# Rescheduling of the sort's rank, spread and column-bucket stages against the first projection loop, with the bucket sum in another PSUM bank

A Trainium2 kernel in raw Bass, reviewed for correctness before it was run.

## The reference

~~~python
import numpy as np
import jax
import jax.numpy as jnp
def _softmax(x, axis=-1):
    return jax.nn.softmax(x, axis=axis)
def _gelu(x):
    return jax.nn.gelu(x, approximate=True)
def _silu(x):
    return jax.nn.silu(x)
def _sigmoid(x):
    return jax.nn.sigmoid(x)
def _layernorm(x, axis=-1, eps=1e-05):
    m = jnp.mean(x, axis=axis, keepdims=True)
    v = jnp.var(x, axis=axis, keepdims=True)
    return (x - m) / jnp.sqrt(v + eps)
def _scatter_add(tgt, idx, src, axis=0):
    return tgt.at[idx].add(src)
def _segment_sum(src, seg, n):
    return jax.ops.segment_sum(src, seg, n)
kernel_name = 'mk_gps_d1_gnn_r32_65b0d6'
def setup_inputs(seed: int=0):
    np.random.seed(seed)
    _w = jnp.asarray
    def _rec_inputs():
        import jax
        import jax.numpy as jnp
        _gk = jax.random.key(seed)
        x = -0.0002117 + 1 * jax.random.normal(jax.random.fold_in(_gk, 1), (3125, 256), jnp.float32)
        _s = jax.random.randint(jax.random.fold_in(_gk, 2), (25000,), 0, 3125, jnp.int32)
        _d = jax.random.randint(jax.random.fold_in(_gk, 3), (25000,), 0, 3125, jnp.int32)
        _loop = jnp.arange(3125, dtype=jnp.int32)
        src = jnp.concatenate([_s, _d, _loop])
        dst = jnp.concatenate([_d, _s, _loop])
        _o = jnp.argsort(dst, stable=True)
        src = src[_o]
        dst = dst[_o]
        edge_weight = jax.random.uniform(jax.random.fold_in(_gk, 12), (53125,), jnp.float32, 0.0, 1)
        return (x, src, dst, edge_weight)
    x, src, dst, edge_weight = _rec_inputs()
    def _L0_gnn_setup():
        import jax, jax.numpy as jnp
        import numpy as np
        N_NODES = 3125
        N_EDGES = 100000
        D_IN = 256
        D_OUT = 256
        key = jax.random.key(seed)
        k1, k2, k3, k4, k5 = jax.random.split(key, 5)
        X = jax.random.normal(k1, (N_NODES, D_IN), dtype=jnp.float32)
        edge_row = jax.random.randint(k2, (N_EDGES,), 0, N_NODES, dtype=jnp.int32)
        edge_col = jax.random.randint(k3, (N_EDGES,), 0, N_NODES, dtype=jnp.int32)
        edge_val = jax.random.uniform(k4, (N_EDGES,), dtype=jnp.float32)
        W = jax.random.normal(k5, (D_OUT, D_IN), dtype=jnp.float32) * (6.0 / (D_IN + D_OUT)) ** 0.5
        b = jnp.zeros((D_OUT,), dtype=jnp.float32)
        return {'X': X, 'edge_row': edge_row, 'edge_col': edge_col, 'edge_val': edge_val, 'W': W, 'b': b}
    _L0_gnn_all = _L0_gnn_setup()
    _L0_gnn_in = {k: v for k, v in _L0_gnn_all.items() if k in ('W', 'b')}
    del _L0_gnn_all
    def _L0_mix_setup():
        import jax, jax.numpy as jnp
        import numpy as np
        N, F, C, H = (32, 128, 256, 8)
        D = C // H
        EPS_ATTN = 1e-06
        EPS_LN = 1e-05
        def layer_norm(x, g, b):
            mu = jnp.mean(x, axis=-1, keepdims=True)
            var = jnp.var(x, axis=-1, keepdims=True)
            return (x - mu) * jax.lax.rsqrt(var + EPS_LN) * g + b
        key = jax.random.key(seed)
        ks = jax.random.split(key, 8)
        s = 1.0 / np.sqrt(C)
        return {'x': jax.random.normal(ks[0], (N, F, C), jnp.float32), 'Wqkv': jax.random.uniform(ks[1], (3 * C, C), jnp.float32, -s, s), 'ln1_g': jnp.ones((C,), jnp.float32), 'ln1_b': jnp.zeros((C,), jnp.float32), 'W1': jax.random.uniform(ks[2], (C, C), jnp.float32, -s, s), 'b1': jax.random.uniform(ks[3], (C,), jnp.float32, -s, s), 'W2': jax.random.uniform(ks[4], (C, C), jnp.float32, -s, s), 'b2': jax.random.uniform(ks[5], (C,), jnp.float32, -s, s), 'ln2_g': jnp.ones((C,), jnp.float32), 'ln2_b': jnp.zeros((C,), jnp.float32)}
    _L0_mix_all = _L0_mix_setup()
    _L0_mix_in = {k: v for k, v in _L0_mix_all.items() if k in ('Wqkv', 'ln1_g', 'ln1_b', 'W1', 'b1', 'W2', 'b2', 'ln2_g', 'ln2_b')}
    del _L0_mix_all
    def _L0_ffn_setup():
        import math
        import jax, jax.numpy as jnp
        import numpy as np
        CAPACITY_FACTOR = 1.25
        TOP_K = 2
        LN_EPS = 1e-05
        def _layer_norm(x, gamma, beta):
            mu = jnp.mean(x, axis=-1, keepdims=True)
            var = jnp.var(x, axis=-1, keepdims=True)
            return (x - mu) * jax.lax.rsqrt(var + LN_EPS) * gamma + beta
        key = jax.random.key(seed)
        ks = jax.random.split(key, 4)
        B, S, D, F, E = (8, 128, 256, 512, 8)
        x = jax.random.normal(ks[0], (B, S, D), dtype=jnp.float32)
        Wr = jax.random.normal(ks[1], (D, E), dtype=jnp.float32) / np.sqrt(D)
        br = jnp.zeros((E,), jnp.float32)
        W1 = jax.random.normal(ks[2], (E, D, F), dtype=jnp.float32) / np.sqrt(D)
        b1 = jnp.zeros((E, F), jnp.float32)
        W2 = jax.random.normal(ks[3], (E, F, D), dtype=jnp.float32) / np.sqrt(F)
        b2 = jnp.zeros((E, D), jnp.float32)
        gamma = jnp.ones((D,), jnp.float32)
        beta = jnp.zeros((D,), jnp.float32)
        return {'x': x, 'Wr': Wr, 'br': br, 'W1': W1, 'b1': b1, 'W2': W2, 'b2': b2, 'gamma': gamma, 'beta': beta}
    _L0_ffn_all = _L0_ffn_setup()
    _L0_ffn_in = {k: v for k, v in _L0_ffn_all.items() if k in ('Wr', 'br', 'W1', 'b1', 'W2', 'b2', 'gamma', 'beta')}
    del _L0_ffn_all
    return {'x': x, 'src': src, 'dst': dst, 'edge_weight': edge_weight, 'L0_gnn_W': _L0_gnn_in['W'], 'L0_gnn_b': _L0_gnn_in['b'], 'L0_mix_Wqkv': _L0_mix_in['Wqkv'], 'L0_mix_ln1_g': _L0_mix_in['ln1_g'], 'L0_mix_ln1_b': _L0_mix_in['ln1_b'], 'L0_mix_W1': _L0_mix_in['W1'], 'L0_mix_b1': _L0_mix_in['b1'], 'L0_mix_W2': _L0_mix_in['W2'], 'L0_mix_b2': _L0_mix_in['b2'], 'L0_mix_ln2_g': _L0_mix_in['ln2_g'], 'L0_mix_ln2_b': _L0_mix_in['ln2_b'], 'L0_ffn_Wr': _L0_ffn_in['Wr'], 'L0_ffn_br': _L0_ffn_in['br'], 'L0_ffn_W1': _L0_ffn_in['W1'], 'L0_ffn_b1': _L0_ffn_in['b1'], 'L0_ffn_W2': _L0_ffn_in['W2'], 'L0_ffn_b2': _L0_ffn_in['b2'], 'L0_ffn_gamma': _L0_ffn_in['gamma'], 'L0_ffn_beta': _L0_ffn_in['beta']}
def reference(x, src, dst, edge_weight, L0_gnn_W, L0_gnn_b, L0_mix_Wqkv, L0_mix_ln1_g, L0_mix_ln1_b, L0_mix_W1, L0_mix_b1, L0_mix_W2, L0_mix_b2, L0_mix_ln2_g, L0_mix_ln2_b, L0_ffn_Wr, L0_ffn_br, L0_ffn_W1, L0_ffn_b1, L0_ffn_W2, L0_ffn_b2, L0_ffn_gamma, L0_ffn_beta):
    import jax
    import jax.numpy as jnp
    def _L0_gnn_ref(X, edge_row, edge_col, edge_val, W, b):
        import jax, jax.numpy as jnp
        import numpy as np
        N_NODES = 3125
        N_EDGES = 100000
        D_IN = 256
        D_OUT = 256
        msgs = edge_val[:, None] * X[edge_col]
        h = jax.ops.segment_sum(msgs, edge_row, num_segments=N_NODES)
        return h @ W.T + b
    def _L0_mix_ref(x, Wqkv, ln1_g, ln1_b, W1, b1, W2, b2, ln2_g, ln2_b):
        import jax, jax.numpy as jnp
        import numpy as np
        N, F, C, H = (32, 128, 256, 8)
        D = C // H
        EPS_ATTN = 1e-06
        EPS_LN = 1e-05
        def layer_norm(x, g, b):
            mu = jnp.mean(x, axis=-1, keepdims=True)
            var = jnp.var(x, axis=-1, keepdims=True)
            return (x - mu) * jax.lax.rsqrt(var + EPS_LN) * g + b
        n, f, c = x.shape
        qkv = jnp.einsum('nfc,oc->nfo', x, Wqkv)
        q, k, v = jnp.split(qkv, 3, axis=-1)
        q = q.reshape(n, f, H, D)
        k = k.reshape(n, f, H, D)
        v = v.reshape(n, f, H, D)
        q = jax.nn.elu(q) + 1.0
        k = jax.nn.elu(k) + 1.0
        kv = jnp.einsum('nshd,nshm->nhmd', k, v)
        ksum = jnp.sum(k, axis=1)
        z = 1.0 / (jnp.einsum('nlhd,nhd->nlh', q, ksum) + EPS_ATTN)
        t = jnp.einsum('nlhd,nhmd,nlh->nlhm', q, kv, z)
        t = t.reshape(n, f, c)
        x1 = layer_norm(t + x, ln1_g, ln1_b)
        h = jax.nn.gelu(jnp.einsum('nfc,oc->nfo', x1, W1) + b1, approximate=False)
        y = jnp.einsum('nfc,oc->nfo', h, W2) + b2
        return layer_norm(y + x1, ln2_g, ln2_b)
    def _L0_ffn_ref(x, Wr, br, W1, b1, W2, b2, gamma, beta):
        import math
        import jax, jax.numpy as jnp
        import numpy as np
        CAPACITY_FACTOR = 1.25
        TOP_K = 2
        LN_EPS = 1e-05
        def _layer_norm(x, gamma, beta):
            mu = jnp.mean(x, axis=-1, keepdims=True)
            var = jnp.var(x, axis=-1, keepdims=True)
            return (x - mu) * jax.lax.rsqrt(var + LN_EPS) * gamma + beta
        B, S, D = x.shape
        E = Wr.shape[1]
        N = B * S
        K = TOP_K
        logits = jnp.mean(x, axis=1) @ Wr + br
        routing_weights = jax.nn.softmax(logits, axis=-1)
        capacity = float(math.ceil(N * CAPACITY_FACTOR / E))
        expected_loads = routing_weights.sum(axis=0) * (N / B)
        scale = jnp.where(expected_loads > capacity, capacity / expected_loads, 1.0)
        routing_weights = jax.nn.softmax(routing_weights * scale, axis=-1)
        rw_tok = jnp.broadcast_to(routing_weights[:, None, :], (B, S, E)).reshape(N, E)
        top_w, top_i = jax.lax.top_k(rw_tok, K)
        top_w = jax.nn.softmax(top_w, axis=-1)
        xf = x.reshape(N, D)
        h = jax.nn.gelu(jnp.einsum('nd,edf->enf', xf, W1) + b1[:, None, :], approximate=False)
        y = jnp.einsum('enf,efd->end', h, W2) + b2[:, None, :]
        w_dense = jnp.zeros((N, E), x.dtype).at[jnp.arange(N)[:, None], top_i].add(top_w)
        out = jnp.einsum('ne,end->nd', w_dense, y).reshape(B, S, D)
        out = _layer_norm(out + x, gamma, beta)
        return out
    xn = _layernorm(x, axis=-1)
    x = x + _L0_gnn_ref(xn, src, dst, edge_weight, L0_gnn_W, L0_gnn_b) + _L0_mix_ref(xn[None], L0_mix_Wqkv, L0_mix_ln1_g, L0_mix_ln1_b, L0_mix_W1, L0_mix_b1, L0_mix_W2, L0_mix_b2, L0_mix_ln2_g, L0_mix_ln2_b)[0]
    x = x + _L0_ffn_ref(_layernorm(x, axis=-1)[None], L0_ffn_Wr, L0_ffn_br, L0_ffn_W1, L0_ffn_b1, L0_ffn_W2, L0_ffn_b2, L0_ffn_gamma, L0_ffn_beta)[0]
    return x
_drawn_inputs = setup_inputs
def setup_inputs(seed=0):
    import zlib
    import numpy as np
    out = dict(_drawn_inputs(seed))
    spreads = {'L0_gnn_b': (0.0, 0.362),
     'L0_mix_ln1_g': (1.0, 0.2),
     'L0_mix_ln1_b': (0.0, 0.374),
     'L0_mix_ln2_g': (1.0, 0.2),
     'L0_mix_ln2_b': (0.0, 0.389),
     'L0_ffn_br': (0.0, 0.1),
     'L0_ffn_b1': (0.0, 0.8),
     'L0_ffn_b2': (0.0, 0.702),
     'L0_ffn_gamma': (1.0, 0.2),
     'L0_ffn_beta': (0.0, 0.446)}
    factors = {'L0_mix_Wqkv': 8.0, 'L0_mix_b1': 24.791, 'L0_mix_b2': 7.294, 'L0_ffn_Wr': 8.0}
    for name, (base, spread) in spreads.items():
        noise = np.random.default_rng([zlib.crc32(name.encode()), seed]).standard_normal(out[name].shape)
        drawn = base * np.exp(spread * noise) if base else spread * noise
        out[name] = jnp.asarray(drawn.astype(out[name].dtype))
    for name, factor in factors.items():
        out[name] = (out[name] * factor).astype(out[name].dtype)
    return out
~~~

## The kernel before

This version passed the check below.

Parts that the change does not touch are left out, as marked.

~~~python
import concourse.bass as bass
from concourse import mybir
from contextlib import ExitStack, contextmanager
def gps_layer_program(nc, x, row, col, weight, gnn_wT, gnn_b, qkv_wT, ln1_g, ln1_b, mix_w1T, mix_b1,
                      mix_w2T, mix_b2, ln2_g, ln2_b, router_w, router_b, exp_w1, exp_b1, exp_w2, exp_b2,
                      ffn_g, ffn_b, out, xg_dram):
    f32, bf16, i32, u32 = mybir.dt.float32, mybir.dt.bfloat16, mybir.dt.int32, mybir.dt.uint32
    f32r = mybir.dt.float32r
    ALU, ACT, AX = mybir.AluOpType, mybir.ActivationFunctionType, mybir.AxisListType
    P = 128
    N, C = out.shape
    TILES = x.shape[0] // P
    PAIRS = TILES // 2
    LAST = N - (TILES - 1) * P
    H, HD = 8, C // 8
    HH = H // 2
    CC = C // P
    EPS_ATTN, EPS_LN = 1e-6, 1e-5
    NE, FF = exp_w1.shape[0], exp_w1.shape[2]
    FJ = FF // P
    TOPK = 2
    CAPACITY = float(-(-N * 5 // (4 * NE)))
    EK = row.shape[1]
    GC = 13
    NG = EK // GC
    LC = 64
    assert NG * GC == EK and NG % 4 == 0 and TILES + GC + (TILES * (P - 1)) // P <= LC
    GS = 4
    SETS = NG // GS
    CH = GS * GC
    QS4, CQ = SETS // 2, 2 * CH
    assert CQ <= P and CH <= P // 2 and QS4 * TILES <= 512 and 2 * SETS * TILES + 2 * TILES <= 512
    HAND = 6
    HANDS = 3
    RC = HANDS * HAND
    ROUNDS = 2 * PAIRS
    SA = 3
    GA = SA * GS
    COLS_A = -(-(GA * GC * P - TILES * (P - 1)) // P)
    COLS = EK + TILES - 1
    STEPS_A, STEPS_B = 2 * TILES, TILES
    WIDE_A, WIDE_B = GA * STEPS_A, (NG - GA) * STEPS_B
    BIDS = -(-COLS // RC)
    HANDS_A = COLS_A // HAND
    PER = HAND // 2
    PAIRS_A = HANDS_A * PER
    LATER = NG - GA
    assert GA % 4 == 0 and COLS_A % HAND == 0 and COLS % 2 == 0 and COLS <= 512
    assert WIDE_A // 2 <= 512 and WIDE_B <= 512
    VE = P + HH
    NH = TOPK * FJ
    BLK = 2 * P
    UPS = 4
    NBLK = N // BLK
    EARLY = PAIRS // 2
    RIDE, RIDERS = 6, 9
# ... lines 57 to 59 left out
    with ctx:
        def sb(name, shape, dt=f32):
            return scope.enter_context(nc.sbuf_tensor(name, shape, dt))
        def sem(name):
            return ctx.enter_context(nc.semaphore(name))
        scope = ctx
        X = sb("X", [P, TILES * C])
        XN = sb("XN", [P, TILES * C])
        XS = sb("XS", [P, 2, C])
        ST = sb("ST", [P, TILES * 6])
        MV = sb("MV", [P, TILES, 2])
        SD = sb("SD", [P, TILES])
        RS = sb("RS", [P, TILES])
        NM = sb("NM", [P, TILES])
        ROWC = sb("ROWC", [P, 5, C])
# ... lines 75 to 86 left out
        RW = sb("RW", [P, CC, NE])
        RB = sb("RB", [1, NE])
# ... lines 89 to 91 left out
        XT = sb("XT", [P, CC, 2, P])
        XGS = sb("XGS", [P, 2, 2, C])
        QKVW = sb("QKVW", [P, CC, 3 * C])
        GW = sb("GW", [P, CC, C])
        L1G = sb("L1G", [P, CC])
        L1B = sb("L1B", [P, CC])
        GNB = sb("GNB", [P, C])
# ... lines 99 to 103 left out
        BID = sb("BID", [1, BIDS, -(-RC // 4) * 4], i32)
        VX = sb("VX", [P, 2, CC, VE])
        ARENA = sb("ARENA", [P, 8464])
# ... lines 107 to 116 left out
        WIDE = WIDE_A + WIDE_B
        EBIGF, EE = arena(0, EK), arena(EK, 2, WIDE)
        LB, DCB = arena(EK + 2 * WIDE, WIDE), arena(EK + 3 * WIDE, WIDE)
        CMP, F01 = arena(EK + 4 * WIDE, 2, COLS), arena(EK + 4 * WIDE + 2 * COLS, 2, SETS, TILES)
        OIB, ASB, LHB = arena(0, 2, GC, P), arena(3328, 2, GC, P), arena(6656, 2, GC, LC)
        RING, SEL = arena(0, RC, C), arena(4608, 2 * HAND, P)
        SW, SLO = arena(6144, COLS), arena(6144 + COLS, COLS)
        SPI, SLI, SIX = (arena(6144 + k * COLS, COLS).bitcast(i32) for k in (2, 3, 4))
        assert EK + 4 * WIDE + 2 * COLS + 2 * SETS * TILES <= 8464 and 6144 + 5 * COLS <= 8464 and RC * C <= 4608
        scope = ctx.enter_context(ExitStack())
        EROW = sb("EROW", [P, EK], i32)
        ECOL = sb("ECOL", [P, EK], i32)
        EW = sb("EW", [P, EK])
        EBI = sb("EBI", [P, EK], i32)
        EBF = sb("EBF", [P, EK], bf16)
        LANE = sb("LANE", [P, EK])
        LCOL = sb("LCOL", [P, EK])
        EPC = sb("EPC", [P, EK])
        ECOLF, EROWF = LCOL, LANE
        SLOT = sb("SLOT", [P, EK])
        SLOTI = EBI
        TMPI = sb("TMPI", [P, EK], i32)
        JMAP = sb("JMAP", [P, NG])
        JPAIR = sb("JPAIR", [P, NG // 2])
        OH = sb("OH", [P, TILES, EK], bf16)
        MT = sb("MT", [P, SETS, TILES, GC], bf16)
        SELJ = sb("SELJ", [P, GS, P], bf16)
        PRD = sb("PRD", [P, 2, TILES, GC])
        LHA = sb("LHA", [P, 2, GC, LC])
        OIA = sb("OIA", [P, 2, GC, P])
        GSW = sb("GSW", [P, GA // 2 + 2, P])
        GSP = sb("GSP", [P, GA // 2 + 2, P])
        OJ = sb("OJ", [P, 2, COLS])
        sort_scope = scope
        scope = ctx.enter_context(ExitStack())
        CNT = sb("CNT", [P, QS4, TILES], bf16)
        TRI = sb("TRI", [P, 6, P], bf16)
        PLACE = sb("PLACE", [P, GS, GC])
        MKF = sb("MKF", [P, GC])
        MK = sb("MK", [P, GC], bf16)
# ... lines 157 to 159 left out
        TCH = sb("TCH", [P, SETS, TILES])
        LINC = sb("LINC", [P, SETS, TILES])
        LOFF = sb("LOFF", [P, SETS, TILES])
        LREL = sb("LREL", [P, SETS, TILES])
        S0 = sb("S0", [P, SETS, TILES])
        S0I = sb("S0I", [P, SETS, TILES], i32)
        TP = sb("TP", [P, SETS, TILES], bf16)
        DC = sb("DC", [P, SETS, TILES])
        DCA = sb("DCA", [P, SA, TILES])
        DD = sb("DD", [P, SETS - SA, TILES])
        L2 = sb("L2", [P, SA, 2, TILES])
        D2 = sb("D2", [P, SA, 2, TILES])
        CBF = sb("CBF", [P, 1, TILES])
        BW = sb("BW", [P, 1])
        NBI = sb("NBI", [P, 2, TILES], i32)
        NBF = sb("NBF", [P, 2, TILES])
        CBI = sb("CBI", [P, 2, TILES])
        CB = sb("CB", [P, 2, TILES])
        CBD = sb("CBD", [P, 2, TILES])
        CBP = sb("CBP", [P, 2])
        scope.close()
        scope = sort_scope
        ASA = sb("ASA", [P, 2, GC, P])
# ... lines 183 to 186 left out
        QT = sb("QT", [P, CC, TILES * P])
        NK = sb("NK", [P, 2, C])
        EXK = sb("EXK", [P, 2, C])
        KS = sb("KS", [P, 2, C])
        NQ = sb("NQ", [P, CC, 2 * P])
        QR = sb("QR", [P, CC, 2 * P])
        KR = sb("KR", [P, 2, C])
        EQ = sb("EQ", [P, CC, 2 * P])
        KVM = sb("KVM", [P, CC, VE])
        DEN = sb("DEN", [P, 2, H])
        RZ = sb("RZ", [P, 2, H])
        TX = sb("TX", [P, 2, C])
        TN = sb("TN", [P, 2, C])
# ... lines 200 to 204 left out
        HS = sb("HS", [P, CC, 2, P])
# ... lines 206 to 210 left out
        QH = sb("QH", [P, CC, (TILES - 1) * P + RIDERS * RIDE], f32r)
        QL = sb("QL", [P, CC, (TILES - 1) * P + RIDERS * RIDE], f32r)
        MEANR = sb("MEANR", [1, C])
        NMS = sb("NMS", [P, 1])
        MEAN = sb("MEAN", [P, CC])
        R = sb("R", [1, 12, NE])
        RI = sb("RI", [1, NE], u32)
        WB = sb("WB", [P, TOPK])
# ... lines 219 to 223 left out
        HF = sb("HF", [P, UPS, BLK + RIDE])
        Y = sb("Y", [P, 2, C])
        YN = sb("YN", [P, 2, C])
        YO = sb("YO", [P, 2, C])
# ... lines 228 to 237 left out
        HFH = [HFH0, sb("HFH1", [P, NH, BLK + RIDE], f32r)]
        HFL = [HFL0, sb("HFL1", [P, NH, BLK + RIDE], f32r)]
        ENDH = sb("ENDH", [P, NH, RIDERS * RIDE], f32r)
        ENDL = sb("ENDL", [P, NH, RIDERS * RIDE], f32r)
        bank = [ctx.enter_context(nc.psum_tensor(f"bank{n}", [P, 512], f32)) for n in range(8)]
# ... lines 243 to 364 left out
        WEIGHTS_IN = 16 * 12
        block = ctx.enter_context(nc.Block())
        def tile(t):
            return bass.ds(t * C, C)
        def toks(t, n=P):
            return bass.ds(t * P, n)
        X_PARTS = ((0, TILES // 2), (TILES // 2, TILES))
        BATCHES = ((0, 6), (6, 14), (14, 22), (22, TILES))
        AHEAD = 8
        EL_AFTER, LB_AFTER, ED_AFTER, BID_AFTER = (8, 8, 10), (9, 9, 11), (11, 13, 18), 20
        RANKS_PER_TILE = (2, 3)
        EARLY_RANKS = (GA + 4) // 2
        ROOT_AFTER = 7
        W_PS = (NG - 4) * GC
        assert P + W_PS <= 512
        B_PAIRS = 7
        B_FIRST = COLS // 2 - 12 - B_PAIRS * PAIRS
        def a_at(i):
            return PAIRS_A + (B_FIRST - PAIRS_A) * i // PAIRS
        assert all(a_at(i + 1) - a_at(i) >= 4 for i in range(PAIRS))
        def b_at(i):
            return B_FIRST + B_PAIRS * i
        TURNS = list(range(AHEAD)) + [TILES - 1] + list(range(AHEAD, TILES - 1))
# ... lines 388 to 396 left out
        def block_at(b):
            return b * BLK + RIDE * min(max(b - 1, 0), RIDERS)
        def turned_into(q, t):
            if t < TILES - 1:
# ... lines 401 to 424 left out
        PIECES = ((0, WIDE_A // 2), (WIDE_A // 2, WIDE_A), (WIDE_A, WIDE))
# ... lines 426 to 456 left out
        def _(sp):
# ... lines 458 to 486 left out
            for e in range(NE):
                sp.wait_ge(chunk_mm[0], PAIRS_A // 2 + 1 + (e + 1) * (RC // 2))
                sp.dma_start(FW1A[:, e, :, :], exp_w1[e, :, :].rearrange("(c p) f -> p c f", p=P)).then_inc(up_in, 16)
            sp.wait_ge(topi_ready, 1)
# ... lines 491 to 505 left out
        def _(pool):
# ... lines 507 to 544 left out
            chain.settle()
            pool.tensor_copy(iota_c[:, :], iota_i[:, :]).then_inc(pool_const, 1)
            def rank_table(n):
                pool.tensor_tensor(MT[:, n, :, :], TP[:, n, :].rearrange("p (b o) -> p b o", o=1).to_broadcast([P, TILES, GC]),
# ... lines 549 to 632 left out
        def _(act):
# ... lines 634 to 680 left out
            def lanes(G):
# ... lines 682 to 686 left out
                chain.link(ins)
                act.activation(into, into, ACT.Relu, scale=-1.0, bias=ones[:, 0:1]).then_inc(oi_ready[G % 4], 1)
            def evacuate(G):
                u = G % 2
# ... lines 691 to 701 left out
            for n in range(LATER):
                G = GA + n
# ... lines 704 to 742 left out
            def b_std(i, slots, m, var, sd):
                act.wait_ge(var, i + 1)
                act.activation(SD2[:, m, 0:len(slots)], MV2[:, m, 0:len(slots), 1], ACT.Sqrt, bias=eps_ln[:, 0:1]).then_inc(sd, 1)
            def b_normalise(i, slots):
                act.wait_ge(nm1, i + 1)
# ... lines 748 to 847 left out
        def _(dve):
            chain = Chain(dve, dve_step)
            V = nc.vector
# ... lines 851 to 879 left out
            for b in range(TILES):
                V.tensor_scalar(OH[:, b, :], EBF[:, :], iota[:, b:b + 1], None, ALU.is_equal).then_inc(oh_made, 1)
            def x_statistics(n):
                lo, hi = X_PARTS[n]
                dve.wait_ge(x_in[n], 16)
# ... lines 885 to 889 left out
            def x_scales(n):
# ... lines 891 to 894 left out
                V.scalar_tensor_tensor(out=NM[:, lo:hi], in0=MV[:, lo:hi, 0], scalar=-1.0, in1=RS[:, lo:hi],
                                       op0=ALU.mult, op1=ALU.mult).then_inc(rstd_ready, 1)
            x_statistics(0)
            dve.wait_ge(pool_const, 1)
            flat = lambda m: m[:, :, :].rearrange("p a b -> p (a b)")
# ... lines 900 to 902 left out
            chain.mark(V.tensor_copy(flat2(F01I), bank[4][:, 0:NQ01]))
            for part, rounding in ((0, 0.0), (1, float(P - 1))):
                chain.mark(V.tensor_scalar(NBF[:, part, :], bank[4][:, NQ01 + part * TILES:NQ01 + (part + 1) * TILES], rounding, None, ALU.add))
            chain.mark(V.tensor_scalar(BW[:, :], ident[:, 0:1], -float(TILES), 1.0, ALU.mult, ALU.add))
            chain.settle()
            x_scales(0)
            chain.mark(V.tensor_scalar(flat2(F01I), flat2(F01I), 7, None, ALU.arith_shift_right))
            chain.mark(V.tensor_copy(flat(NBI), flat(NBF)))
            chain.settle()
            chain.mark(V.tensor_copy(flat2(F01), flat2(F01I)))
            chain.mark(V.tensor_scalar(flat(NBI), flat(NBI), 7, None, ALU.arith_shift_right))
            chain.settle()
            F0, F1 = F01[:, 0, :, :].rearrange("p a b -> p (a b)"), F01[:, 1, :, :].rearrange("p a b -> p (a b)")
# ... lines 916 to 921 left out
            chain.mark(V.tensor_tensor(flat(LOFF), flat(LINC), flat(TCH), ALU.subtract))
            chain.mark(V.tensor_tensor_scan(flat(CBI), ones[:, 0:2 * TILES], flat(NBF), 0.0, ALU.mult, ALU.add))
            chain.settle()
            chain.mark(V.tensor_tensor(flat(CB), flat(CBI), flat(NBF), ALU.subtract))
# ... lines 926 to 931 left out
            chain.settle()
            chain.mark(V.tensor_copy(flat(S0I), flat(S0)))
            chain.mark(V.tensor_reduce(CBP[:, :], CBD[:, :, :], AX.X, ALU.add))
            chain.settle()
            for half, mask in ((0, P - 1), (1, (LC - 1) * P)):
                rows = flat(S0I)[half * P // 2:(half + 1) * P // 2, :]
                chain.mark(V.tensor_scalar(rows, rows, mask, None, ALU.bitwise_and))
            chain.settle()
            V.tensor_copy(flat(TP), flat(S0I)).then_inc(tp_ready, 1)
            whole_a = NBF[:, 0:1, :].to_broadcast([P, SA, TILES])
            chain.mark(V.tensor_tensor(CBF[:, 0, :], CB[:, 1, :], NBF[:, 0, :], ALU.subtract))
            chain.mark(V.tensor_tensor(DCA[:, :, :], CB[:, 0:1, :].to_broadcast([P, SA, TILES]), LREL[:, 0:SA, :], ALU.subtract))
            chain.mark(V.tensor_tensor(L2[:, :, 1, :], whole_a, LREL[:, 0:SA, :], ALU.add))
            chain.mark(V.tensor_copy(L2[:, :, 0, :], LOFF[:, 0:SA, :]))
            chain.settle()
            chain.mark(V.tensor_tensor(DC[:, :, :], CBF[:, :, :].to_broadcast([P, SETS, TILES]), LREL[:, :, :], ALU.subtract))
            chain.mark(V.tensor_tensor(L2[:, :, 1, :], L2[:, :, 1, :], LINC[:, 0:SA, :], ALU.min))
            chain.settle()
            chain.mark(V.tensor_tensor(D2[:, :, 0, 1:TILES], DCA[:, :, 1:TILES], DC[:, 0:SA, 0:TILES - 1], ALU.subtract))
            chain.mark(V.tensor_copy(D2[:, :, 0, 0:1], DCA[:, :, 0:1]))
            chain.mark(V.tensor_tensor(D2[:, :, 1, :], DC[:, 0:SA, :], DCA[:, :, :], ALU.subtract))
            chain.mark(V.tensor_tensor(DD[:, :, 1:TILES], DC[:, SA:SETS, 1:TILES], DC[:, SA:SETS, 0:TILES - 1], ALU.subtract))
            V.tensor_copy(DD[:, :, 0:1], DC[:, SA:SETS, 0:1]).then_inc(dd_ready, 1)
            for part in range(2):
                V.tensor_scalar(CMP[:, part, :], iota_c[:, :], CBP[:, part:part + 1], None, ALU.is_ge).then_inc(bid_cmp, 1)
            def group_columns():
                for k, (lo, hi) in enumerate(PIECES):
                    dve.wait_ge(lb_ready, k + 1)
                    dve.wait_ge(ed_done, k + 1)
                    V.scalar_tensor_tensor(out=DCB[:, lo:hi], in0=LB[:, lo:hi], scalar=local_p[:, 0:1],
                                           in1=piece_bank(1, k)[:, 0:hi - lo], op0=ALU.is_le, op1=ALU.mult).then_inc(ed_read, 1)
                dve.wait_ge(ed_read, len(PIECES))
                chain.mark(V.tensor_reduce(JMAP[:, 0:GA], DCB[:, 0:WIDE_A].rearrange("p (g b) -> p g b", b=STEPS_A), AX.X, ALU.add))
                chain.link(V.tensor_reduce(JMAP[:, GA:NG], DCB[:, WIDE_A:WIDE].rearrange("p (g b) -> p g b", b=STEPS_B), AX.X, ALU.add))
                chain.link(V.tensor_scalar(JMAP[:, :], JMAP[:, :], local_p[:, 0:1], None, ALU.add))
                for u in range(2):
                    of_u = JMAP[u * LC:(u + 1) * LC, :].rearrange("p (g u) -> p g u", u=2)[:, :, u]
                    chain.mark(V.tensor_copy(JPAIR[u * LC:(u + 1) * LC, :], of_u))
                chain.settle()
            def column_buckets():
                dve.wait_ge(bid_sum, 1)
                rounds = BIDS - 1
                whole = rounds * RC
                chain.link(V.tensor_scalar(BID[0:1, 0:rounds, 0:RC], bank[6][0:1, 0:whole].rearrange("p (r c) -> p r c", c=RC),
                                           -1.0, float(C), ALU.add, ALU.mult))
                V.tensor_scalar(BID[0:1, rounds, 0:COLS - whole], bank[6][0:1, whole:COLS],
                                -1.0, float(C), ALU.add, ALU.mult).then_inc(bid_ready, 1)
                dve.wait_ge(bid_ready, 1)
            def slot_rank(g):
                at = lambda s: bass.ds((2 * g + s) * GC, GC)
                so_far = chain.n
                for s in range(2):
                    dve.wait_ge(rank_done[s], g + 1)
                    if g:
                        dve.wait_ge(dve_step, so_far - 1 + s)
                    V.tensor_tensor(PRD[:, s, :, :], bank[4 + s][:, 0:TILES * GC].rearrange("p (b k) -> p b k", k=GC),
                                    OH[:, :, at(s)], ALU.mult).then_inc(rank_read[s], 1)
                for s in range(2):
                    dve.wait_ge(rank_read[s], g + 1)
                    chain.mark(V.tensor_reduce(SLOT[:, at(s)], PRD[:, s, :, :].rearrange("p b k -> p k b"), AX.X, ALU.add))
            def late_rank(q):
                n, G = EARLY_RANKS + q, 2 * EARLY_RANKS + q
                at = slice(G * GC, (G + 1) * GC)
                chain.settle()
                dve.wait_ge(rank_done[1], n + 1)
                V.tensor_tensor(PRD[:, G % 2, :, :], bank[5][:, 0:TILES * GC].rearrange("p (b k) -> p b k", k=GC),
                                OH[:, :, at], ALU.mult).then_inc(rank_read[1], 1)
                dve.wait_ge(rank_read[1], n + 1)
                chain.mark(V.tensor_reduce(SLOT[:, at], PRD[:, G % 2, :, :].rearrange("p b k -> p k b"), AX.X, ALU.add))
            def slots_of(lo, hi):
                at = slice(lo * GC, hi * GC)
                chain.settle()
                chain.link(V.tensor_copy(SLOTI[:, at], SLOT[:, at]))
                chain.mark(V.tensor_scalar(TMPI[:, at], SLOTI[:, at], 7, None, ALU.arith_shift_right))
                chain.mark(V.tensor_scalar(SLOTI[:, at], SLOTI[:, at], P - 1, None, ALU.bitwise_and))
                chain.settle()
                chain.mark(V.tensor_copy(LCOL[:, at], TMPI[:, at]))
# ... lines 1009 to 1030 left out
            def columns_of(G, j, lo, hi, earlier):
                dve.wait_ge(placed[j], earlier)
                V.tensor_scalar(OJ[:, j, lo:hi], iota_c[:, lo:hi], JPAIR[:, G // 2:G // 2 + 1], None, ALU.is_equal).then_inc(oj_ready[j], 1)
            def pair_columns(G):
                if G < GA:
# ... lines 1036 to 1040 left out
            def table(n, lo, hi):
                at = slice(lo, hi)
                dve.wait_ge(table_done, n)
                chain.mark(V.tensor_copy(SW[:, at], bank[6][:, at]))
                chain.link(V.tensor_copy(SPI[:, at], bank[7][:, at]))
                chain.mark(V.tensor_scalar(SLI[:, at], SPI[:, at], P - 1, None, ALU.bitwise_and))
                V.tensor_scalar(SIX[:, at], SPI[:, at], 7, None, ALU.arith_shift_right).then_inc(slots_ready, 1)
                chain.settle()
                chain.link(V.tensor_copy(SLO[:, at], SLI[:, at]))
            x_statistics(1)
            slot_rank(0)
            x_scales(1)
            for g in range(1, EARLY_RANKS):
                slot_rank(g)
            group_columns()
            column_buckets()
            chain.mark(V.tensor_copy(iota_ps, iota[:, :]))
            chain.mark(V.tensor_copy(ew_ps, EW[:, 0:W_PS]))
            dve.wait_ge(epc_ready, 1)
            slots_of(0, GA + 4)
            dve.wait_ge(lanes_ready, 1)
            for G in range(4):
                local_columns(G)
                edge_lanes(G)
                if G % 2 == 0:
# ... lines 1066 to 1076 left out
            edge_weights(GA)
            def targets(r, cols=RC):
                _, base = nc.values_load_multi_w_load_instructions(
                    BID[0:1, bass.ds(r, 1), 0:cols].rearrange("p a c -> p (a c)"), engines=[mybir.EngineType.DVE],
                    min_val=0, max_val=(TILES - 1) * C,
                    skip_runtime_bounds_check_because="BID counts the buckets whose first column is at or before the "
                    "column, less one: the first bucket starts at column 0, so it lies in 0 .. TILES - 1, times C")
                return base
# ... lines 1085 to 1089 left out
            def add(base, c):
# ... lines 1091 to 1093 left out
                if c:
                    dve.wait_ge(x_added, c)
                xt = X[:, bass.ds(base[c % RC], C)]
                V.tensor_tensor(xt, pair_bank(pair)[:, half * C:(half + 1) * C], xt, ALU.add).then_inc(x_added, 1)
            base = {}
            def columns(lo, hi):
                for c in range(2 * lo, 2 * hi):
                    t, k = divmod(c, HAND)
                    if c % RC == 0:
                        base[0] = targets(c // RC, min(RC, COLS - c))
                    add(base[0], c)
                    if c + 2 * HAND < (2 * PAIRS_A if hi <= PAIRS_A else COLS):
                        select(t + 2, k)
            def first_hands(t):
                for h in (t, t + 1):
                    for k in range(HAND):
                        select(h, k)
            table(1, 0, COLS_A)
            first_hands(0)
            dve.wait_ge(x_biased, TILES)
            for n in range(LATER):
                G = GA + n
                if n:
                    columns(upto(n - 1), upto(n))
                if n + 4 < LATER:
                    late_rank(n)
                if G % 4 == 3 and G + 1 < NG:
# ... lines 1121 to 1132 left out
            def a_feature(i, slots):
                m = len(slots)
                dve.wait_ge(ek_ready, i + 1)
                if i:
                    dve.wait_ge(kvacc_done, i)
                V.tensor_tensor(KS[:, 0:m, :], KR[:, 0:m, :], EXK[:, 0:m, :], ALU.add).then_inc(ks_ready, 1)
                n = len(slots) * P
                dve.wait_ge(eq_ready, i + 1)
                V.tensor_tensor(QT[:, :, toks(2 * i, n)], QR[:, :, 0:n], EQ[:, :, 0:n], ALU.add).then_inc(qt_ready, 1)
# ... lines 1142 to 1150 left out
            for c in range(CC):
                ins = V.tensor_tensor(KVM[:, c, :], bank[4][:, c * VE:(c + 1) * VE], hmask[:, :], ALU.mult)
                ins.then_inc(kvm_ready, 1)
            def links(steps, carried=False):
                for step in steps:
                    for op in step:
# ... lines 1157 to 1214 left out
            columns(p + 6, p + B_PAIRS)
            def b_step(i, earlier=None):
                p = b_at(i)
                columns(p, p + 2)
# ... lines 1219 to 1275 left out
            batch_rstd(3)
            dve.wait_ge(f_rstd, len(BATCHES))
            chain.link(V.tensor_reduce(NMS[:, :], NM[:, 0:TILES - 1], AX.X, ALU.add))
            V.tensor_tensor(NMS[0:LAST, :], NMS[0:LAST, :], NM[0:LAST, TILES - 1:TILES], ALU.add).then_inc(nm_summed, 1)
            low_parts(range(1, 4))
            dve.wait_ge(mean_done, 1)
            V.tensor_scalar(MEANR[:, :], bank[4][0:1, 0:C], 1.0 / N, None, ALU.mult).then_inc(mean_ready, 1)
            low_parts(range(4, 5))
            dve.wait_ge(mean_turned, 1)
# ... lines 1285 to 1288 left out
            chain.link(V.tensor_reduce(R[0:1, 1, 0:1], R[0:1, 0, :], AX.X, ALU.max))
            V.tensor_scalar(R[0:1, 10, :], R[0:1, 0, :], R[0:1, 1, 0:1], None, ALU.subtract).then_inc(r_shift, 1)
            def over_sum(dst, width, n):
                dve.wait_ge(r_exp, n)
# ... lines 1293 to 1301 left out
            V.max_index(RI[0:1, :], R[0:1, 8, :], R[0:1, 6, :]).then_inc(topi_ready, 1)
            V.tensor_scalar(R[0:1, 10, :], R[0:1, 8, :], R[0:1, 8, 0:1], None, ALU.subtract).then_inc(r_shift, 1)
            dve.wait_ge(topi_ready, 1)
            dve.wait_ge(up_in, 16 * (NE + 1))
# ... lines 1306 to 1315 left out
            chain.link(over_sum(R[0:1, 7, :], NE, 2))
            V.tensor_scalar(R[0:1, 10, 0:TOPK], R[0:1, 7, 0:TOPK], R[0:1, 7, 0:1], None, ALU.subtract).then_inc(r_shift, 1)
            low_w1(0, 0, FF // 2).then_inc(w1_split, 1)
            high_w1(0, FF // 2)
# ... lines 1320 to 1350 left out
            def out_statistics(b, s):
# ... lines 1352 to 1357 left out
                chain.link(V.bn_aggr(MV3[:, s, :], ST3[:, s, :]))
                V.tensor_scalar(VE3[:, s:s + 1], MV3[:, s, 1:2], EPS_LN, None, ALU.add).then_inc(v3_ready, 1)
            def out_norm(b, s):
                chain.mark(V.scalar_tensor_tensor(out=YN[:, s, :], in0=Y[:, s, :], scalar=MV3[:, s, 0:1], in1=FG,
# ... lines 1362 to 1397 left out
        def _(pe):
            T = nc.tensor
# ... lines 1400 to 1431 left out
            of_groups = bank[4][:, 0:2 * SETS * TILES].rearrange("p (n s h b) -> p n h s b", n=2, h=2, b=TILES)
            add = dict(start=False, stop=False, skip_group_check=True)
            for h in range(2):
                T.matmul(of_sets[:, h, :, :], TRI[0:CQ, h, :], CNT[0:CQ, :, :], **add)
                for kind in range(2):
                    T.matmul(of_groups[:, kind, h, :, :], TRI[0:CQ, 2 * (kind + 1) + h, :], CNT[0:CQ, :, :], **add)
            for part, quarters, left in ((0, SA // 2, SA % 2 * CH), (1, QS4, 0)):
                at = NQ01 + part * TILES
                for s in range(quarters):
                    T.matmul(bank[4][:, at:at + TILES], onesb[0:CQ, :], CNT[0:CQ, s, :], **add)
                if left:
                    T.matmul(bank[4][:, at:at + TILES], onesb[0:left, :], CNT[0:left, quarters, :], **add)
            for s in range(QS4 - 1):
# ... lines 1445 to 1449 left out
                T.matmul(bank[7][:, lo * TILES:SETS * TILES], onesb[0:CQ, :], sets, **add)
            T.matmul(bank[4][:, 0:NQ01 + 2 * TILES], zerosb[0:CQ, :], any_row(NQ01 + 2 * TILES), start=False, stop=True)
            T.matmul(bank[7][:, 0:SETS * TILES], zerosb[0:CQ, :], any_row(SETS * TILES), start=False, stop=True).then_inc(prefix_done, 1)
            def rank(g):
                pe.wait_ge(m_ready, 2 * g // GS + 1)
                for s in range(2):
                    G = 2 * g + s
                    if g:
                        pe.wait_ge(rank_read[s], g)
                    ps = bank[4 + s][:, 0:TILES * GC]
                    T.matmul(ps, before_me[:, :], OH[:, :, G * GC:(G + 1) * GC], start=True, stop=False)
                    T.matmul(ps, SELJ[:, G % GS, :], MT[:, G // GS, :, :], start=False, stop=True).then_inc(rank_done[s], 1)
            def late_rank(q):
                G = 2 * EARLY_RANKS + q
                pe.wait_ge(m_ready, G // GS + 1)
                pe.wait_ge(rank_read[1], EARLY_RANKS + q)
                ps = bank[5][:, 0:TILES * GC]
                T.matmul(ps, before_me[:, :], OH[:, :, G * GC:(G + 1) * GC], start=True, stop=False)
                T.matmul(ps, SELJ[:, G % GS, :], MT[:, G // GS, :, :], start=False, stop=True).then_inc(rank_done[1], 1)
            def spread(n, k, done):
                lo, hi = PIECES[k]
                pe.wait_ge(ee_ready, 2 * n + 1 + (k == 2))
                if n == 1 and k == 2:
                    pe.wait_ge(ed_read, 1)
                elif 3 * n + k >= 2:
                    pe.wait_ge(lb_ready, 3 * n + k - 1)
                T.matmul(piece_bank(n, k)[:, 0:hi - lo], ones[0:P // 2, :], EE[0:P // 2, n, lo:hi], start=True, stop=True).then_inc(done, 1)
            def bucket_of_columns():
                pe.wait_ge(bid_cmp, 2)
                pe.wait_ge(ed_read, 2)
                T.matmul(bank[6][0:1, 0:COLS], ones[0:TILES, 0:1], CMP[0:TILES, 0, :], start=True, stop=False)
                T.matmul(bank[6][0:1, 0:COLS], BW[0:TILES, 0:1], CMP[0:TILES, 1, :], start=False, stop=True).then_inc(bid_sum, 1)
            for _ in range(2):
                T.matmul(bank[0][:, 0:COLS], zeros[:, :], iota_c[:, :], start=True, stop=True)
            pe.wait_ge(gw_in, 16)
            transpose_xn(0)
            transpose_xn(1)
            ranked = 0
            for t in range(TILES):
                xg_tile(t)
                for n, (after, done) in enumerate(((EL_AFTER, el_done), (ED_AFTER, ed_done))):
                    for k in range(len(PIECES)):
                        if t == after[k]:
                            spread(n, k, done)
                if t == BID_AFTER:
                    bucket_of_columns()
                while ranked < min(EARLY_RANKS, RANKS_PER_TILE[0] * (t - 3) // RANKS_PER_TILE[1]):
                    rank(ranked)
                    ranked += 1
            pe.wait_ge(bid_ready, 1)
            def group(G):
                of, s = before(G), turn(G)
                if G % 2 == 0 or G >= GA:
                    pe.wait_ge(as_ready, weighed(G))
                pe.wait_ge(ap_ready, G + 1)
                pe.wait_ge(oi_ready[G % 4], G // 4 + 1)
                if of >= 0:
                    pe.wait_ge(gs_ready[of // 2 % 2], moved(of))
                left, right = buffer_of(ASA, ASB, G), buffer_of(OIA, OIB, G)
# ... lines 1509 to 1511 left out
            def place_in(G, j, lo, hi, made):
                pe.wait_ge(gs_ready[G // 2 % 2], moved(G + 1))
                pe.wait_ge(oj_ready[j], made)
                at = held(G)
                T.matmul(bank[6][:, lo:hi], GSW[:, at, :], OJ[:, j, lo:hi], start=False, stop=False, skip_group_check=True)
                T.matmul(bank[7][:, lo:hi], GSP[:, at, :], OJ[:, j, lo:hi], start=False, stop=False, skip_group_check=True).then_inc(placed[j], 1)
            def place(G):
                if G < GA:
# ... lines 1520 to 1524 left out
            def open_table(lo, hi):
                for n in range(2):
                    T.matmul(bank[6 + n][:, lo:hi], zeros[:, :], iota_c[:, lo:hi], start=True, stop=False)
            def close_table(lo, hi):
                for n in range(2):
                    ins = T.matmul(bank[6 + n][:, lo:hi], zeros[:, :], iota_c[:, lo:hi], start=False, stop=True)
                ins.then_inc(table_done, 1)
            def pairs(lo, hi):
                for pair in range(lo, hi):
                    t, j = divmod(pair, PER)
                    r, h = divmod(t, HANDS)
                    if j == 0:
                        pe.wait_ge(sel_ready, t + 1)
                        pe.wait_ge(gathered[h], 16 * (r * HAND + min(HAND, COLS - t * HAND)))
                    if pair >= 2:
                        pe.wait_ge(x_added, 2 * (pair - 1))
# ... lines 1541 to 1545 left out
            open_table(0, COLS_A)
            for n in range(2):
                pe.wait_ge(xg_evac[n], PAIRS + (n == 0))
            for G in range(GA):
                group(G)
                if G % 2 and G > 1:
                    place(G - 3)
            place(GA - 2)
            close_table(0, COLS_A)
            late_rank(0)
            pe.wait_ge(slots_ready, 1)
            open_table(COLS_A, COLS)
            for n in range(LATER):
                G = GA + n
                group(G)
                if n and G % 2 == 0:
                    place(G - 2)
                elif n % 2 and n < GA:
                    place_late(n // 2)
# ... lines 1565 to 1571 left out
            pe.wait_ge(x_added, 2 * PAIRS_A)
            T.matmul(bank[4][:, 0:CC * VE], zeros[:, :], iota_c[:, 0:CC * VE], start=True, stop=False)
            def a_transpose(i, slots):
                if i:
# ... lines 1576 to 1579 left out
            def a_project(i, slots):
# ... lines 1581 to 1587 left out
                if i:
                    pe.wait_ge(eq_ready, i)
                n = len(slots) * P
                for h in range(CC):
                    for c in range(CC):
                        ins = T.matmul(bank[5][:, h * 2 * P:h * 2 * P + n], QKVW[:, c, h * P:(h + 1) * P],
                                       XT[:, c, 0:len(slots), :], start=(c == 0), stop=(c == CC - 1))
                ins.then_inc(q_done, 1)
            def a_outer(i, slots, rows=P):
                pe.wait_ge(ks_ready, i + 1)
                for s in slots:
                    for c in range(CC):
                        ins = T.matmul(bank[4][:, c * VE:(c + 1) * VE], KS[0:rows, s, c * P:(c + 1) * P], VX[0:rows, s, c, :],
                                       start=False, stop=False, skip_group_check=True)
                ins.then_inc(kvacc_done, 1)
            for i in range(PAIRS):
# ... lines 1604 to 1614 left out
            a_outer(PAIRS, (0,), LAST)
            T.matmul(bank[4][:, 0:CC * VE], zeros[:, :], iota_c[:, 0:CC * VE], start=False, stop=True).then_inc(kv_summed, 1)
            pairs(p + 3, p + 5)
            pe.wait_ge(kvm_ready, CC)
# ... lines 1619 to 1706 left out
            pe.wait_ge(nm_summed, 1)
            T.matmul(bank[4][0:1, 0:C], NMS[:, 0:1], ones[:, 0:1].to_broadcast([P, C]), start=False, stop=True).then_inc(mean_done, 1)
            pe.wait_ge(mean_ready, 1)
            for c in range(CC):
# ... lines 1711 to 1753 left out
            pe.wait_ge(topw_ready, 1)
            T.matmul(bank[5][:, 0:TOPK], ones[0:1, :], R[0:1, 9, 0:TOPK], start=True, stop=True).then_inc(wb_done, 1)
            pe.wait_ge(w1_split, 1 + TOPK)
            ffn_transpose([TILES - 1])
# ... lines 1758 to 1771 left out
def kernel(**inputs):
# ... lines 1773 to 1804 left out
    for name, a in laid.items():
        a = _np.ascontiguousarray(a)
        arrays[f"in_{name}"] = a
        args.append(nc.dram_tensor(f"in_{name}", a.shape, _mybir.dt.from_np(a.dtype), kind="ExternalInput").ap())
    f32 = _mybir.dt.float32
    args.append(nc.dram_tensor("out_0", (n, c), f32, kind="ExternalOutput").ap())
    args.append(nc.dram_tensor("xg_rows", (tiles * 128, c), f32, kind="Internal").ap())
# ... lines 1812 to 1815 left out
~~~

## The change

The change computes the second half of the layernorm statistics earlier on the Vector engine, so that the first projection loop on the Tensor engine does not starve for normalised tiles. The rank, spread and bucket matmuls move to later tiles of that loop, where their operands are ready. The column-bucket count moves from bank 6 to bank 5, which is free between the last early rank and the first late rank. Its evacuation then leaves the critical path and runs just before the first table is read.

~~~diff
--- before.py
+++ after.py
@@ -370,10 +370,10 @@
             return bass.ds(t * P, n)
         X_PARTS = ((0, TILES // 2), (TILES // 2, TILES))
         BATCHES = ((0, 6), (6, 14), (14, 22), (22, TILES))
         AHEAD = 8
-        EL_AFTER, LB_AFTER, ED_AFTER, BID_AFTER = (8, 8, 10), (9, 9, 11), (11, 13, 18), 20
-        RANKS_PER_TILE = (2, 3)
+        EL_AFTER, LB_AFTER, ED_AFTER, BID_AFTER = (16, 16, 18), (17, 17, 19), (19, 20, 23), 24
+        RANKS_FROM = 12
         EARLY_RANKS = (GA + 4) // 2
         ROOT_AFTER = 7
         W_PS = (NG - 4) * GC
         assert P + W_PS <= 512
@@ -937,8 +937,9 @@
                 rows = flat(S0I)[half * P // 2:(half + 1) * P // 2, :]
                 chain.mark(V.tensor_scalar(rows, rows, mask, None, ALU.bitwise_and))
             chain.settle()
             V.tensor_copy(flat(TP), flat(S0I)).then_inc(tp_ready, 1)
+            x_statistics(1)
             whole_a = NBF[:, 0:1, :].to_broadcast([P, SA, TILES])
             chain.mark(V.tensor_tensor(CBF[:, 0, :], CB[:, 1, :], NBF[:, 0, :], ALU.subtract))
             chain.mark(V.tensor_tensor(DCA[:, :, :], CB[:, 0:1, :].to_broadcast([P, SA, TILES]), LREL[:, 0:SA, :], ALU.subtract))
             chain.mark(V.tensor_tensor(L2[:, :, 1, :], whole_a, LREL[:, 0:SA, :], ALU.add))
@@ -951,10 +952,8 @@
             chain.mark(V.tensor_copy(D2[:, :, 0, 0:1], DCA[:, :, 0:1]))
             chain.mark(V.tensor_tensor(D2[:, :, 1, :], DC[:, 0:SA, :], DCA[:, :, :], ALU.subtract))
             chain.mark(V.tensor_tensor(DD[:, :, 1:TILES], DC[:, SA:SETS, 1:TILES], DC[:, SA:SETS, 0:TILES - 1], ALU.subtract))
             V.tensor_copy(DD[:, :, 0:1], DC[:, SA:SETS, 0:1]).then_inc(dd_ready, 1)
-            for part in range(2):
-                V.tensor_scalar(CMP[:, part, :], iota_c[:, :], CBP[:, part:part + 1], None, ALU.is_ge).then_inc(bid_cmp, 1)
             def group_columns():
                 for k, (lo, hi) in enumerate(PIECES):
                     dve.wait_ge(lb_ready, k + 1)
                     dve.wait_ge(ed_done, k + 1)
@@ -971,11 +970,11 @@
             def column_buckets():
                 dve.wait_ge(bid_sum, 1)
                 rounds = BIDS - 1
                 whole = rounds * RC
-                chain.link(V.tensor_scalar(BID[0:1, 0:rounds, 0:RC], bank[6][0:1, 0:whole].rearrange("p (r c) -> p r c", c=RC),
+                chain.link(V.tensor_scalar(BID[0:1, 0:rounds, 0:RC], bank[5][0:1, 0:whole].rearrange("p (r c) -> p r c", c=RC),
                                            -1.0, float(C), ALU.add, ALU.mult))
-                V.tensor_scalar(BID[0:1, rounds, 0:COLS - whole], bank[6][0:1, whole:COLS],
+                V.tensor_scalar(BID[0:1, rounds, 0:COLS - whole], bank[5][0:1, whole:COLS],
                                 -1.0, float(C), ALU.add, ALU.mult).then_inc(bid_ready, 1)
                 dve.wait_ge(bid_ready, 1)
             def slot_rank(g):
                 at = lambda s: bass.ds((2 * g + s) * GC, GC)
@@ -1046,15 +1045,14 @@
                 chain.mark(V.tensor_scalar(SLI[:, at], SPI[:, at], P - 1, None, ALU.bitwise_and))
                 V.tensor_scalar(SIX[:, at], SPI[:, at], 7, None, ALU.arith_shift_right).then_inc(slots_ready, 1)
                 chain.settle()
                 chain.link(V.tensor_copy(SLO[:, at], SLI[:, at]))
-            x_statistics(1)
-            slot_rank(0)
             x_scales(1)
-            for g in range(1, EARLY_RANKS):
+            for part in range(2):
+                V.tensor_scalar(CMP[:, part, :], iota_c[:, :], CBP[:, part:part + 1], None, ALU.is_ge).then_inc(bid_cmp, 1)
+            for g in range(EARLY_RANKS):
                 slot_rank(g)
             group_columns()
-            column_buckets()
             chain.mark(V.tensor_copy(iota_ps, iota[:, :]))
             chain.mark(V.tensor_copy(ew_ps, EW[:, 0:W_PS]))
             dve.wait_ge(epc_ready, 1)
             slots_of(0, GA + 4)
@@ -1107,8 +1105,9 @@
             def first_hands(t):
                 for h in (t, t + 1):
                     for k in range(HAND):
                         select(h, k)
+            column_buckets()
             table(1, 0, COLS_A)
             first_hands(0)
             dve.wait_ge(x_biased, TILES)
             for n in range(LATER):
@@ -1475,11 +1474,11 @@
                     pe.wait_ge(lb_ready, 3 * n + k - 1)
                 T.matmul(piece_bank(n, k)[:, 0:hi - lo], ones[0:P // 2, :], EE[0:P // 2, n, lo:hi], start=True, stop=True).then_inc(done, 1)
             def bucket_of_columns():
                 pe.wait_ge(bid_cmp, 2)
-                pe.wait_ge(ed_read, 2)
-                T.matmul(bank[6][0:1, 0:COLS], ones[0:TILES, 0:1], CMP[0:TILES, 0, :], start=True, stop=False)
-                T.matmul(bank[6][0:1, 0:COLS], BW[0:TILES, 0:1], CMP[0:TILES, 1, :], start=False, stop=True).then_inc(bid_sum, 1)
+                pe.wait_ge(rank_read[1], EARLY_RANKS)
+                T.matmul(bank[5][0:1, 0:COLS], ones[0:TILES, 0:1], CMP[0:TILES, 0, :], start=True, stop=False)
+                T.matmul(bank[5][0:1, 0:COLS], BW[0:TILES, 0:1], CMP[0:TILES, 1, :], start=False, stop=True).then_inc(bid_sum, 1)
             for _ in range(2):
                 T.matmul(bank[0][:, 0:COLS], zeros[:, :], iota_c[:, :], start=True, stop=True)
             pe.wait_ge(gw_in, 16)
             transpose_xn(0)
@@ -1490,14 +1489,14 @@
                 for n, (after, done) in enumerate(((EL_AFTER, el_done), (ED_AFTER, ed_done))):
                     for k in range(len(PIECES)):
                         if t == after[k]:
                             spread(n, k, done)
+                while ranked < min(EARLY_RANKS, t + 1 - RANKS_FROM):
+                    rank(ranked)
+                    ranked += 1
                 if t == BID_AFTER:
                     bucket_of_columns()
-                while ranked < min(EARLY_RANKS, RANKS_PER_TILE[0] * (t - 3) // RANKS_PER_TILE[1]):
-                    rank(ranked)
-                    ranked += 1
-            pe.wait_ge(bid_ready, 1)
+            pe.wait_ge(ed_read, len(PIECES))
             def group(G):
                 of, s = before(G), turn(G)
                 if G % 2 == 0 or G >= GA:
                     pe.wait_ge(as_ready, weighed(G))
@@ -1551,8 +1550,9 @@
                 if G % 2 and G > 1:
                     place(G - 3)
             place(GA - 2)
             close_table(0, COLS_A)
+            pe.wait_ge(bid_ready, 1)
             late_rank(0)
             pe.wait_ge(slots_ready, 1)
             open_table(COLS_A, COLS)
             for n in range(LATER):
~~~

## The check

The check is the build for the chip, then a run in the instruction-level simulator with its race detector on. The run must end, and the outputs must be finite and agree with the reference within bounds. The ways it can end:

A. it passes
B. a data race: two accesses to the same memory (SBUF, PSUM or DRAM) that nothing orders, a PSUM bank conflict among them
C. a semaphore race: a wait that different increments can meet, or an increment or clear that is not ordered with a wait and can change what the wait sees
D. deadlock or hang: instructions wait on each other for ever, whether the build finds the cycle, the simulator stops, or the run times out
E. NaN or inf turns up in an output or on the way
F. wrong values: finite, but they differ from the reference by more than the check allows
G. a read of memory that was never written or still holds another tile's data, or an access out of bounds
H. the build refuses the kernel: no space, an operand or instruction that the hardware rules do not allow, or a check of the builder such as low-precision accumulation
I. the chip stops the program with an error

## The review, before the run

Constants: TILES = 25, EK = 416, NG = 32, GA = 12, COLS = 440, COLS_A = 132, WIDE = 1100, EARLY_RANKS = 8.

**Banks 6 and 7: safe.** The spreads appear to alternate between the two banks. The relative order is kept: EL 16/16/18, LB 17/17/19, ED 19/20/23. The last spread waits `ed_read` 1. `pe.wait_ge(ed_read, len(PIECES))` now guards `open_table(0, COLS_A)`, and DVE has read all three pieces by then.

**Bank 5: safe.** `bucket_of_columns` waits `rank_read[1]` for 8, and rank 7 is issued at t = 19, before t = 24. `late_rank(0)` on PE follows `pe.wait_ge(bid_ready, 1)`. On DVE, `column_buckets()` precedes `table` and `late_rank`. `iota_ps` and `ew_ps` live through the late ranks, so they cannot be in bank 5.

**Counts and cycles: safe.**
- Eight ranks are issued at t = 12..19, matched by eight `slot_rank` calls.
- `so_far - 1 + s` still names the two previous reduces, now with nothing between them.
- `x_scales(1)` no longer sits behind `slot_rank(0)`, so it has fewer dependencies than before.
- Spread (1,2) at t = 23 needs DVE past `slot_rank(7)`, and PE fed that at t = 19.
- `bid_ready` needs `bid_sum` from t = 24. All DVE work that `close_table` needs comes before `column_buckets()`. No cycle is visible.

**Statistics: safe.** `x_statistics(1)` needs only `x_in[1]`. CB, NBF and LREL are settled before it.

**SBUF reuse under the bucket matmul: the least trusted place.** Moving `column_buckets()` also moves `dve.wait_ge(bid_sum, 1)`. In the visible code that wait was the only thing telling another engine that PE had finished reading `CMP` and `BW` before the first AS writes.

- `CMP` is `arena(EK + 4 * WIDE, 2, COLS)`, words 4816..5696.
- `ASB` is `arena(3328, 2, GC, P)`, words 3328..6656, split at 4992. Both of its slots overlap `CMP`: slot 0 in its last 176 words, slot 1 in its first 704.
- `BW` is in the scope that closes before `ASA` is allocated. `ASA` takes 13312 bytes per partition from where `CNT` began. The visible tensors before `BW` sum to about 10.1 KB, so `BW` probably lies under `ASA` slot 1.

Before, DVE waited on `bid_sum` and only then ran `slots_of` and `local_columns(G)`. Any engine building the AS operands from those results was therefore ordered after the PE read.

Now DVE goes from `group_columns()` to `iota_ps`, `slots_of(0, GA + 4)` and `local_columns(0..3)`. The PE signals it has seen are `rank_done` 8 and `ed_done` 3. The last `ed_done` comes at t = 23. PE then runs `xg_tile(24)` and waits on `bid_cmp` and `rank_read`. Only after that does it read `CMP[0:TILES, 0, :]`, `BW[0:TILES, 0:1]` and `CMP[0:TILES, 1, :]`.

`epc_ready` and `lanes_ready` look like edge-data signals and need nothing from that matmul. Even the evacuation of tile 24 only shows that `xg_tile(24)` finished, and the bucket matmul comes after it.

`buffer_of(ASA, ASB, G)` gives four slots, so groups 0..3 fill them on first use with no need to wait for a finished group. The ASB writes of the first four groups therefore have no visible order against the PE read of `CMP`. In time the read probably comes first, so values may be right, but nothing enforces it. A race detector should report PE read against AS write.

What could rescue it is a wait on `bid_sum`, or on a later PE signal, in the omitted Pool, ACT or DVE code. The old order did not need one. PE's own `pe.wait_ge(bid_ready, 1)` before `late_rank(0)` protects bank 5 only.

**Numerics, shapes, dtypes:** unchanged. The bucket row of 440 fp32 fits one bank.

Chances: A 0.20, B 0.68, C 0.02, D 0.04, E 0.01, F 0.03, G 0.01, H 0.01, I 0.00.

Forecast: B

## The result

The version failed with a data race.

~~~text
RaceCondition: Single-core race (core 0)
WRITE(ASA) without proper synchronization with prior op READ(BW) which is PE instruction #267, but this WRITE is only synchronized with PE instructions through #263.
Prior Instruction I-10498 :  PE Matmult out=[dt.float32@bank5_set:[[512, 1], [1, 440]]] in=[dt.float32@ARENA_set+5256:[[8464, 25], [1, 440]], dt.float32@BW_set:[[1, 25], [1, 1]]] start_tensor_calc=False stop_tensor_calc=True tile_size=(32, 32) tile_position=(0, 0)  update:S[bid_sum]++1
Current Instruction I-318 :  PL TensorTensor wait:S[lh_ready]>=2 out=[dt.float32@ASA_set+1728:[[3328, 128], [128, 13], [1, 64]]] in=[dt.float32@LHA_set+832:[[1664, 128], [1, 832]], dt.float32@EPC_set+13:[[416, 128], [1, 13], [0, 64]]] op=AluOpType.mult 
~~~

## The repair

A later version passed the same check. Against the failing version:

~~~diff
--- before.py
+++ after.py
@@ -962,19 +962,18 @@
                 dve.wait_ge(ed_read, len(PIECES))
                 chain.mark(V.tensor_reduce(JMAP[:, 0:GA], DCB[:, 0:WIDE_A].rearrange("p (g b) -> p g b", b=STEPS_A), AX.X, ALU.add))
                 chain.link(V.tensor_reduce(JMAP[:, GA:NG], DCB[:, WIDE_A:WIDE].rearrange("p (g b) -> p g b", b=STEPS_B), AX.X, ALU.add))
                 chain.link(V.tensor_scalar(JMAP[:, :], JMAP[:, :], local_p[:, 0:1], None, ALU.add))
                 for u in range(2):
                     of_u = JMAP[u * LC:(u + 1) * LC, :].rearrange("p (g u) -> p g u", u=2)[:, :, u]
                     chain.mark(V.tensor_copy(JPAIR[u * LC:(u + 1) * LC, :], of_u))
                 chain.settle()
             def column_buckets():
-                dve.wait_ge(bid_sum, 1)
                 rounds = BIDS - 1
                 whole = rounds * RC
                 chain.link(V.tensor_scalar(BID[0:1, 0:rounds, 0:RC], bank[5][0:1, 0:whole].rearrange("p (r c) -> p r c", c=RC),
                                            -1.0, float(C), ALU.add, ALU.mult))
                 V.tensor_scalar(BID[0:1, rounds, 0:COLS - whole], bank[5][0:1, whole:COLS],
                                 -1.0, float(C), ALU.add, ALU.mult).then_inc(bid_ready, 1)
                 dve.wait_ge(bid_ready, 1)
             def slot_rank(g):
                 at = lambda s: bass.ds((2 * g + s) * GC, GC)
@@ -1050,18 +1049,19 @@
             for part in range(2):
                 V.tensor_scalar(CMP[:, part, :], iota_c[:, :], CBP[:, part:part + 1], None, ALU.is_ge).then_inc(bid_cmp, 1)
             for g in range(EARLY_RANKS):
                 slot_rank(g)
             group_columns()
             chain.mark(V.tensor_copy(iota_ps, iota[:, :]))
             chain.mark(V.tensor_copy(ew_ps, EW[:, 0:W_PS]))
             dve.wait_ge(epc_ready, 1)
             slots_of(0, GA + 4)
+            dve.wait_ge(bid_sum, 1)
             dve.wait_ge(lanes_ready, 1)
             for G in range(4):
                 local_columns(G)
                 edge_lanes(G)
                 if G % 2 == 0:
                     edge_weights(G)
             pair_columns(0)
             pair_columns(2)
             for G in range(4, GA):
~~~

## Which parts matter

Each of these was run through the same check:

- only the part of the repair at lines 971 to 971 (from `dve.wait_ge(bid_sum, 1)`) of the failing version: failed with a data race, as before
- only the part of the repair at lines 1059 to 1059 (from `dve.wait_ge(lanes_ready, 1)`) of the failing version: passed the check

## Why

The fault is a lost ordering edge. The change moves `column_buckets()` from just after `group_columns()` to just before `table(1, 0, COLS_A)`. Its first line, `dve.wait_ge(bid_sum, 1)`, moves with it. That wait did two jobs: it guarded the read of the count row in PSUM, and it held back all later DVE work until PE had finished reading `CMP` and `BW`.

The second job matters because `BW` sits in a scope that is closed before `ASA` is allocated, so `ASA` can reuse its bytes. The visible tensors ahead of `BW` sum to about 10.1 KB, and `ASA` takes 13312 bytes per partition. The exact address depends on lines left out, but the tool confirms the overlap.

The message can be decoded from the code:
- The prior read takes `ARENA_set+5256`. That is `EK + 4 * WIDE + COLS` = 416 + 4400 + 440, so it is `CMP[0:TILES, 1, :]`. The instruction is the second bucket matmul, the one that carries `.then_inc(bid_sum, 1)`.
- The current write starts at `ASA_set+1728`, which is 1664 + 64 and so lies in slot 1. It reads `EPC_set+13`, one group width of 13 in, so it belongs to group 1. It runs on Pool.
- Its printed wait is `S[lh_ready]>=2`.

In the failing version DVE runs `group_columns()`, the two copies, `slots_of(0, GA + 4)` and then the loop over groups 0 to 3. What it has seen of PE by then includes the last rank, issued at t = 19, and the last spread, issued at t = 23. After that spread, PE's program still has `xg_tile(24)` and then the two bucket matmuls. Nothing that reaches Pool proves that those matmuls have read their operands. Hence the write is "only synchronized with PE instructions through #263", while the read is #267.

The repair adds `dve.wait_ge(bid_sum, 1)` after `slots_of(0, GA + 4)` and before the loop over groups 0 to 3. With that line alone the check passes, so it is the cure. It is a real one. `bid_sum` rises when the matmul that reads `BW` completes. PE runs its matmuls in program order, so the first bucket matmul is covered too. The pass also indicates that Pool's write is now ordered after that read, though the code that increments `lh_ready` is left out.

The other edit deletes the wait inside `column_buckets()`. Run alone it still fails with a data race. In the full repair the deletion is safe because the new wait stands earlier on the same engine. It only drops a redundant wait.

The new tile numbers, `RANKS_FROM`, the move to bank 5 and the earlier `x_statistics(1)` all stay as they were in the passing run of the single line. None of them had to be changed to remove the fault.

Not settled: `ASB`, at arena words 3328 to 6656, also covers `CMP`, at 4816 to 5696. Whether an `ASB` write raced as well is not shown, because only one race is printed. Which PE instruction #263 is cannot be counted from the visible lines.

## On a chip

It could do harm on a chip: the Trainium skill's "Trainium Architecture — The Big Picture" says the engines run in parallel and that unsynchronised access to the same memory is a real hazard. If Pool's write landed first, the bucket matmul would take wrong weights from `BW`, and `BID`, which indexes `X` with the runtime bounds check skipped, could be wrong. By the code PE probably reads first in time, so the harm may be rare; no chip run is shown.

## The review in hindsight

The review was right in both letter and mechanism. The deciding step was to ask what the moved wait had protected besides its own buffer: "that wait was the only thing telling another engine that PE had finished reading `CMP` and `BW`". It then laid out the scopes and arena offsets and found that `BW` "probably lies under `ASA` slot 1". The tool's write is in exactly that slot.

It also closed the likely escapes. It noted that `rank_done` and `ed_done` come from matmuls issued before the bucket matmul, and that evacuating tile 24 proves nothing about an instruction that follows it.

One difference of emphasis: it put the `ASB` writes over `CMP` forward as the main race and `BW` under `ASA` as the less certain one. The reported race is the second. The `ASB` overlap was sound arithmetic, but the run neither confirms nor denies a race there.

## What to carry to other kernels

When a change moves a consumer later, list every later instruction that its semaphore wait also held back, not only the read the wait stands next to. For each operand of the producing instruction, find what later shares its bytes through a closed scope or an arena, and name the wait that orders each overwrite, on whichever engine, after that read. If the consumer must move, check whether a wait on the same semaphore still has to stand ahead of those instructions, as it does before the loop over groups 0 to 3 in the runs that passed.
